# A change to a kernel

A Trainium2 kernel in Tile for eight cores. Each change is traced through the code before it is run; then its result is given, and at the end why.

## The inputs

From the reference program:

~~~python
kernel_name = 'mk_pixart_seq_d2_seqx_r4_8d52cf'
~~~

The reference program's inputs, by name, type and shape, before any split over the cores:

~~~text
x: bfloat16 [2, 1024, 256]
ctx_1024: bfloat16 [2, 154, 256]
cond_1024: bfloat16 [2, 256]
L0_xcond_Wq: bfloat16 [256, 256]
L0_xcond_bq: bfloat16 [256]
L0_xcond_Wkv: bfloat16 [256, 512]
L0_xcond_bkv: bfloat16 [512]
L0_xcond_Wp: bfloat16 [256, 256]
L0_xcond_bp: bfloat16 [256]
L0_xcond_Wss_q: bfloat16 [256, 512]
L0_xcond_bss_q: bfloat16 [512]
L0_xcond_Wss_kv: bfloat16 [256, 512]
L0_xcond_bss_kv: bfloat16 [512]
L1_xcond_ln_gamma: bfloat16 [256]
L1_xcond_ln_beta: bfloat16 [256]
L1_xcond_Wq: bfloat16 [256, 256]
L1_xcond_Wk: bfloat16 [256, 256]
L1_xcond_Wv: bfloat16 [256, 256]
L1_xcond_router_W: bfloat16 [768, 3]
L1_xcond_router_b: bfloat16 [3]
L1_xcond_e_w1: bfloat16 [3, 768, 512]
L1_xcond_e_b1: bfloat16 [3, 512]
L1_xcond_e_w2: bfloat16 [3, 512, 256]
L1_xcond_e_b2: bfloat16 [3, 256]
L1_xcond_gate_w1: bfloat16 [768, 256]
L1_xcond_gate_b1: bfloat16 [256]
L1_xcond_gate_w2: bfloat16 [256, 256]
L1_xcond_gate_b2: bfloat16 [256]
L1_xcond_out_w: bfloat16 [256, 256]
L1_xcond_out_b: bfloat16 [256]
~~~

## The kernel

This version passes the check below. Parts that the changes do not touch are left out, as marked.

~~~python
from contextlib import ExitStack
from concourse import bass, mybir
from concourse.libnrt import get_dma_mask_from_physical, ArmIdentity
from concourse.replica_groups import logical_to_physical_core_id
BF = mybir.dt.bfloat16
F32 = mybir.dt.float32
ACT = mybir.ActivationFunctionType
ALU = mybir.AluOpType
AX = mybir.AxisListType
EPS = 1e-5
NK, NR, HK = 154, 26, 77
def input_shard_spec():
    return {
        "x": ("core_a", ("core_b", "hbm"), None),
        "ctx_1024": ("core_a", None, None),
        "cond_1024": ("core_a", None),
    }
def kernel(tc, ins, outs):
    nc = tc.nc
    out = outs[0]
    x_d = ins["x"][0]
    ctx_d = ins["ctx_1024"][0]
    cond_d = ins["cond_1024"]
    I0 = {k[len("L0_xcond_"):]: v for k, v in ins.items() if k.startswith("L0_xcond_")}
    I1 = {k[len("L1_xcond_"):]: v for k, v in ins.items() if k.startswith("L1_xcond_")}
    with ExitStack() as es:
        cp = es.enter_context(tc.sbuf_pool(name="const", bufs=1))
        wk = es.enter_context(tc.sbuf_pool(name="work", bufs=2))
        pp = es.enter_context(tc.psum_pool(name="ps", bufs=3))
        def ct(shape, dt, name):
            return cp.tile(shape, dt, name=name)
        def pmm(shape, dt=F32):
            return pp.tile(shape, dt, name="mm", tag="mm", bufs=5)
        def psc():
            return pp.tile([128, 4, 128], F32, name="sc", tag="sc", bufs=3)
        V, A, P, T = nc.vector, nc.scalar, nc.gpsimd, nc.tensor
        def rows(v, n):
            return v.rearrange("(r c) -> r c", c=128)
        xt = ct([128, 2, 256], BF, "xt")
        ctx = ct([HK, 2, 256], BF, "ctx")
        rowsA = ct([10, 128], BF, "rowsA")
        rowsB = ct([20, 128], BF, "rowsB")
        brow = ct([128, 1920], BF, "brow")
        rW = ct([128, 6, 3], BF, "rW")
        WA = ct([128, 4096], BF, "WA")
        P.dma_start(out=rowsA[0:2, :], in_=rows(cond_d[0], 2))
        P.dma_start(out=rowsA[6:10, :], in_=rows(I0["bss_kv"], 4))
        nc.sync.dma_start(out=ctx[:], in_=ctx_d.rearrange("(p j) c -> p j c", j=2))
        nc.sync.dma_start(out=xt[:], in_=x_d.rearrange("(t p) c -> p t c", p=128))
        def wload(src, name, kt, n, at=None):
            t = ct([128, kt, n], BF, name) if at is None else WA[:, at:at + kt * n].rearrange("p (k n) -> p k n", k=kt)
            nc.sync.dma_start(out=t if at is not None else t[:], in_=src.rearrange("(k p) n -> p k n", p=128))
            return t
        def rload(t, r, v, n):
            nc.sync.dma_start(out=t[r:r + n, :], in_=rows(v, n))
        def brload(c, v, eng=None):
            (eng or nc.sync).dma_start(out=brow[0:1, c:c + v.shape[0]], in_=v.rearrange("(o n) -> o n", o=1))
        ident = ct([128, 128], BF, "ident")
# ... lines 59 to 61 left out
        ones = ct([128, 128], BF, "ones")
# ... lines 63 to 80 left out
        V.memset(ebase[:], 2.718281828459045)
        rload(rowsA, 2, I0["bss_q"], 4)
        Wsskv = wload(I0["Wss_kv"], "Wsskv", 2, 512, 0)
        Wkv = wload(I0["Wkv"], "Wkv", 2, 512, 2048)
        Wssq = wload(I0["Wss_q"], "Wssq", 2, 512, 1024)
        rload(rowsB, 0, I0["bq"], 2)
        Wq0 = wload(I0["Wq"], "Wq0", 2, 256, 3072)
        Wk1 = wload(I1["Wk"], "Wk1", 2, 256, 3584)
        brload(1664, I0["bkv"][256:512])
        Wq1 = wload(I1["Wq"], "Wq1", 2, 256)
        Wv1 = wload(I1["Wv"], "Wv1", 2, 256)
        Wp = wload(I0["Wp"], "Wp", 2, 256)
        Gw1 = wload(I1["gate_w1"], "Gw1", 6, 256)
        brload(1024, I0["bp"])
        rload(rowsB, 2, I1["ln_gamma"], 2)
        W1 = [wload(I1["e_w1"][0], "W1_0", 6, 512)]
        rload(rowsB, 4, I1["ln_beta"], 2)
        rload(rowsB, 6, I1["gate_b1"], 2)
        nc.sync.dma_start(out=rowsB[8:20, :], in_=I1["e_b1"].rearrange("e (r c) -> (e r) c", c=128))
        W1.append(wload(I1["e_w1"][1], "W1_1", 6, 512))
        nc.sync.dma_start(out=rW[:], in_=I1["router_W"].rearrange("(k p) n -> p k n", p=128))
        W1.append(wload(I1["e_w1"][2], "W1_2", 6, 512))
        Gw2 = wload(I1["gate_w2"], "Gw2", 2, 256)
        W2 = ct([128, 12, 256], BF, "W2")
        nc.sync.dma_start(out=W2[:], in_=I1["e_w2"].rearrange("e (k p) n -> p (e k) n", p=128))
        Wo = wload(I1["out_w"], "Wo", 2, 256)
        P.affine_select(out=ident[:], in_=ident[:], pattern=[[-1, 128]], compare_op=ALU.is_equal, fill=0.0, base=0, channel_multiplier=1)
        P.affine_select(out=mask8[:], in_=mask8[:], pattern=[[-16, 8]], compare_op=ALU.is_ge, fill=0.0, base=0, channel_multiplier=1)
        mhalf = ct([128, 2], F32, "mhalf")
        P.memset(mhalf[:], -0.5)
        P.affine_select(out=mask8[:], in_=mask8[:], pattern=[[16, 8]], compare_op=ALU.is_ge, fill=0.0, base=15, channel_multiplier=-1)
        P.affine_select(out=blk[:], in_=blk[:], pattern=[[-32, 4]], compare_op=ALU.is_ge, fill=0.0, base=0, channel_multiplier=1)
        P.affine_select(out=blk[:], in_=blk[:], pattern=[[32, 4]], compare_op=ALU.is_ge, fill=0.0, base=NR - 1, channel_multiplier=-1)
        xkvR = ct([128, 2, 4, 32], BF, "xkvR")
        P.memset(xkvR[:], 0.0)
        krem = ct([128, 2, 8, 32], BF, "krem")
        vrem = ct([128, 4, 4, 17], BF, "vrem")
        P.memset(krem[:], 0.0)
        fl = [None]
        def fill(n, w=256):
            if fl[0] is None:
                fl[0] = pp.tile([128, 512], F32, name="fl", tag="sc", bufs=3)
            for _ in range(n):
                T.matmul(fl[0][:, 0:w], lhsT=ones[:], rhs=zt[:, 0:w], start=True, stop=True)
        def ln_stat(src, i, mv, n):
            V.bn_stats(out=st9[:n, i, 0:6], in_=src)
            V.bn_aggr(out=mv, in_=st9[:n, i, :])
        def ln_apply(dst, src, mv, rs, i, n):
            V.tensor_scalar(out=dst, in0=src, scalar1=mv[:n, i, 0:1], scalar2=rs[:n, i:i + 1], op0=ALU.subtract, op1=ALU.mult)
        mask128 = ct([128, 8, 128], BF, "mask128")
        kT = ct([128, 2, NK], BF, "kT")
        km = ct([128, 2, 8, 128], BF, "km")
        def mk_mask(j):
            if j < 4:
                A.activation(mask128[:, j, :], ones[:], ACT.Copy, scale=mask8[:, j:j + 1])
            else:
                P.tensor_scalar(out=mask128[:, j, :], in0=ones[:], scalar1=mask8[:, j:j + 1], scalar2=1.0, op0=ALU.mult, op1=ALU.mult)
        def mk_km(hg):
            m, q = hg // 2, hg % 2
            V.tensor_tensor(out=km[:, m, q * 4:q * 4 + 4, :], in0=kT[:, m, 0:128].unsqueeze(1).to_broadcast([128, 4, 128]), in1=mask128[:, q * 4:q * 4 + 4, :], op=ALU.mult)
# ... lines 141 to 155 left out
        qT = ct([128, 2, 256], BF, "qT")
        def mod_mm(W):
            pss = pmm([128, 4])
            for m in range(4):
                for k in range(2):
                    T.matmul(pss[:, m:m + 1], lhsT=W[:, k, m * 128:(m + 1) * 128], rhs=su[:, k:k + 1], start=(k == 0), stop=(k == 1))
            return pss
        def mod_add(w, pss):
            V.scalar_tensor_tensor(out=ss[:, w, :], in0=pss[:], scalar=0.5, in1=colsA[:, 2 + w * 4:6 + w * 4], op0=ALU.mult, op1=ALU.add)
        def front():
# ... lines 166 to 217 left out
            pX = [pp.tile([128, 256], BF, name="pX", tag="sc", bufs=3) for _ in range(2)]
# ... lines 219 to 228 left out
            fill(1)
            pQ = [pmm([128, 256]) for _ in range(2)]
            for m in range(2):
                for k in range(2):
                    T.matmul(pQ[m][:], lhsT=Wq0[:, k, m * 128:(m + 1) * 128], rhs=xqT[:, k, :], start=(k == 0), stop=(k == 1))
            V.tensor_scalar(out=qT[:, 0, :], in0=pQ[0][:], scalar1=colsB[:, 0:1], scalar2=None, op0=ALU.add)
            A.activation(qT[:, 1, :], pQ[1][:], ACT.Identity, bias=colsB[:, 1:2])
            pV = pmm([128, 256])
            for k in range(2):
                T.matmul(pV[:], lhsT=xkvT[:, k, 0:128], rhs=Wkv[:, k, 256:512], start=(k == 0), stop=False)
            T.matmul(pV[:], lhsT=ones[:], rhs=brow[:, 1664:1920], start=False, stop=True)
            A.copy(vext[:, :, 0:16], pV[:].rearrange("p (h d) -> p h d", d=16))
            for m in range(2):
                P.tensor_tensor(out=krem[:, m, :, 0:NR], in0=kT[:, m, 128:NK].unsqueeze(1).to_broadcast([128, 8, NR]), in1=mask8[:].unsqueeze(2).to_broadcast([128, 8, NR]), op=ALU.mult)
            P.tensor_copy(vrem[:, :, :, 16], blk[:].unsqueeze(1).to_broadcast([128, 4, 4]))
            P.tensor_copy(anch[:], colsA[:, 0:2])
            brload(1536, I1["router_b"], P)
            brload(768, I1["gate_b2"], P)
            brload(0, I1["e_b2"].rearrange("e h -> (e h)"), P)
            brload(1280, I1["out_b"], P)
            fl[0] = None
        ops = []
        NOW = {"T": 16.5, "A": 17.0, "V": 16.45, "P": 18.7}
        class Bank:
            def __init__(self, shape, dt=F32, tag="mm"):
                self.shape, self.dt, self.tag, self.tile, self.left, self.end = shape, dt, tag, None, 0, 0.0
            def __getitem__(self, key):
                if self.tile is None:
                    self.tile = pp.tile(self.shape, self.dt, name="b" + self.tag, tag=self.tag, bufs=SLOTS[self.tag])
                return self.tile[key]
        SLOTS = {"sc": 3, "mm": 5}
        class Op:
            pass
        def op(eng, dur, fn, deps=(), banks=(), rel=0.0):
            o = Op()
            o.eng, o.dur, o.fn, o.deps, o.banks, o.rel, o.end, o.prio = eng, dur / 1000, fn, [d for d in deps if d], list(banks), rel, None, 0.0
            for b in o.banks:
                b.left += 1
            ops.append(o)
            return o
        def lat(a, b):
            if a.eng == b.eng:
                return 0.13 if a.eng in "VP" else (0.0 if a.eng == "T" else 0.08)
            return 0.17
        def schedule():
            for o in reversed(ops):
                o.prio += o.dur
                for d in o.deps:
                    d.prio = max(d.prio, o.prio + lat(d, o))
            free, used, todo, order = dict(NOW), {"sc": [], "mm": []}, list(ops), []
            live = {"sc": 0, "mm": 0}
            freed = {"sc": [0.0] * 3, "mm": [0.0] * 5}
            opened = set()
            while todo:
                best = {}
                for o in todo:
                    if any(d.end is None for d in o.deps):
                        continue
                    st = max([free[o.eng], o.rel] + [d.end + lat(d, o) for d in o.deps])
                    ok = True
                    for b in o.banks:
                        if b not in opened:
                            if not freed[b.tag]:
                                ok = False
                                break
                            st = max(st, min(freed[b.tag]) + 0.17)
                    if ok:
                        best.setdefault(o.eng, []).append((st, o))
                pick = None
                for eng, c in best.items():
                    st, o = min(c, key=lambda x: x[0])
                    for st2, o2 in sorted(c, key=lambda x: -x[1].prio):
                        if o2.prio > o.prio + 0.3 and st2 < st + 0.7 * o.dur or st2 <= st + 0.05 and o2.prio > o.prio:
                            st, o = st2, o2
                            break
                    if pick is None or st < pick[0]:
                        pick = (st, o)
                st, o = pick
                o.end = st + o.dur
                free[o.eng] = o.end
                for b in o.banks:
                    if b not in opened:
                        opened.add(b)
                        freed[b.tag].remove(min(freed[b.tag]))
                    b.left -= 1
                    b.end = max(b.end, o.end)
                    if b.left == 0:
                        freed[b.tag].append(b.end)
                todo.remove(o)
                order.append((st, len(order), o))
            for _, _, o in sorted(order, key=lambda x: x[:2]):
                o.fn()
        def mmv(out, l, r, start, stop):
            T.matmul(out, lhsT=l, rhs=r, start=start, stop=stop, skip_group_check=True)
        C = 0.52
        PT = ct([128, 2, 16, 128], BF, "PT")
        PR = ct([128, 2, 4, 128], BF, "PR")
        K1T = ct([128, 2, NK], BF, "K1T")
        WqT = ct([128, 2, 2, 128], BF, "WqT")
        G = ct([128, 2, NK], BF, "G")
        V1 = ct([HK, 2, 256], BF, "V1")
        hb = ct([128, 14], BF, "hb")
        hbF = ct([128, 14], F32, "hbF")
        nxT = ct([128, 2, 256], BF, "nxT")
        x1 = ct([128, 2, 256], F32, "x1")
        OT = ct([128, 2, 256], BF, "OT")
        evT = ct([128, 2, 256], BF, "evT")
        pr = ct([128, 2, 3], F32, "pr")
        hT = ct([128, 2, 14, 128], BF, "hT")
        g = ct([128, 2, 256], F32, "g")
        tg = ct([128, 2, 256], F32, "tg")
        mine = [ct([128, 256], BF, f"mine{t}") for t in range(2)]
        toks = [slice(0, 128), slice(128, 256)]
        pO = [Bank([128, 16, 17]) for _ in range(2)]
        kmo = [None] + [op("V", 335, lambda hg=hg: mk_km(hg)) for hg in range(1, 4)]
        bV2 = Bank([128, 256])
        def f_v2():
            for k in range(2):
                mmv(bV2[:], xkvR[:, k, :, :], Wkv[:, k, 256:512], k == 0, False)
            mmv(bV2[:], ones[:], brow[:, 1664:1920], False, True)
        def f_vrem():
            V.tensor_tensor(out=vrem[:, :, :, 0:16], in0=bV2[:].rearrange("p (g j d) -> p g j d", g=4, j=4), in1=blk[:].unsqueeze(1).unsqueeze(3).to_broadcast([128, 4, 4, 16]), op=ALU.mult)
        v2o = op("T", 400, f_v2, banks=[bV2])
        vrem_o = op("V", 335, f_vrem, [v2o], [bV2])
        pvs = [None, None]
        prev_s = prev_e = None
        for i in range(10):
            t, hg = i // 5, i % 5
            b = Bank([128, 4, 128], tag="sc")
            def f_s(b=b, t=t, hg=hg):
                for j in range(4):
                    if hg < 4:
                        mmv(b[:, j, :], km[:, hg // 2, (hg % 2) * 4 + j, :], qT[:, hg // 2, toks[t]], True, True)
                    else:
                        mmv(b[:, j, :], krem[:, j // 2, (j % 2) * 4:(j % 2) * 4 + 4, :], qT[:, j // 2, toks[t]], True, True)
            def f_e(b=b, t=t, hg=hg):
                A.activation(PT[:, t, hg * 4:hg * 4 + 4, :] if hg < 4 else PR[:, t], b[:], ACT.Exp, scale=0.25)
            def f_pv(t=t, hg=hg):
                for j in range(4):
                    if hg < 4:
                        h = hg * 4 + j
                        mmv(pO[t][:, h, :], PT[:, t, h, :], vext[:, h, :], h == 0, False)
                    else:
                        mmv(pO[t][:, j * 4:j * 4 + 4, :], PR[:, t, j, :], vrem[:, j], False, j == 3)
            so = op("T", 270, f_s, [prev_s, kmo[hg] if hg < 4 else None], [b])
            eo = op("A", 478, f_e, [so, prev_e], [b])
            pvs[t] = op("T", 75 if hg < 4 else 145, f_pv, [eo, pvs[t], vrem_o if hg == 4 else None], [pO[t]])
# ... lines 376 to 379 left out
        def f_k1():
            for m in range(2):
                for k in range(2):
                    mmv(bK1[:, m, :], Wk1[:, k, m * 128:(m + 1) * 128], ctxT[:, k, :], k == 0, k == 1)
        def f_w():
            for h in range(2):
                for f in range(2):
                    T.transpose(bW[:, h, f, :], Wq1[:, f, h * 128:(h + 1) * 128], ident[:])
        def f_g():
            for f in range(2):
                for h in range(2):
                    mmv(bG[:, f, :], WqT[:, h, f, :], K1T[:, h, :], h == 0, h == 1)
        def f_v1(j):
            for k in range(2):
                mmv(bV1[j][:HK], ctxT[:, k, j * HK:(j + 1) * HK], Wv1[:, k, :], k == 0, k == 1)
        o = op("T", 320, f_k1, banks=[bK1])
        k1o = op("V", 385, lambda: V.tensor_copy(K1T[:], bK1[:]), [o], [bK1])
        o = op("T", 266, f_w, banks=[bW])
        wqo = op("V", 331, lambda: V.tensor_copy(WqT[:], bW[:]), [o], [bW])
        o = op("T", 320, f_g, [k1o, wqo], [bG])
        go = op("V", 385, lambda: V.tensor_scalar(out=G[:], in0=bG[:], scalar1=1.0 / 16, scalar2=None, op0=ALU.mult), [o], [bG])
# ... lines 401 to 403 left out
            v1o.append(op("V", 331, lambda j=j: V.tensor_copy(V1[:, j, :], bV1[j][:HK]), [o], [bV1[j]]))
        o = op("T", 30, lambda: T.transpose(bB[:], rowsB[:], ident[0:20, 0:20]), banks=[bB], rel=20.6)
        cbo = op("V", 85, lambda: V.tensor_copy(colsB[:, 2:20], bB[:, 2:20]), [o], [bB])
        def w1(i, k):
            if i < 2:
                return Gw1[:, k, i * 128:(i + 1) * 128]
            return W1[(i - 2) // 4][:, k, ((i - 2) % 4) * 128:((i - 2) % 4 + 1) * 128]
        WREL = [19.6, 22.6, 24.0, 25.2]
        HREL = [22.6, 24.0, 25.2, 25.2]
        bA = Bank([128, 14])
        bH = Bank([14, 128], BF)
        def f_anch(r):
            for i in r:
                for k in range(2):
                    T.matmul(bA[:, i:i + 1], lhsT=w1(i, 4 + k), rhs=anch[:, k:k + 1], start=(k == 0), stop=(k == 1))
        o = None
        for q, r in enumerate((range(2), range(2, 6), range(6, 10), range(10, 14))):
            o = op("T", 52 * len(r), lambda r=r: f_anch(r), [o], [bA], rel=WREL[q])
        o = hbfo = op("V", 83, lambda: V.tensor_tensor(out=hbF[:], in0=bA[:], in1=colsB[:, 6:20], op=ALU.add), [o, cbo], [bA])
        o = op("P", 130, lambda: P.tensor_copy(hb[:], hbF[:]), [o])
        o = op("T", 70, lambda: T.transpose(bH[:], hb[:], ident[:]), [o], [bH])
        hbo = op("V", 131, lambda: V.tensor_copy(hbT[0:14, :], bH[:]), [o], [bH])
        nxo, evo, x1o, exps = [None] * 2, [None] * 2, [None] * 2, [None] * 2
        def post(t):
            tok = toks[t]
            rD = wk.tile([128, 16], F32, name="rD")
            O = wk.tile([128, 256], BF, name="O")
            mv = wk.tile([128, 1, 2], F32, name="mvn")
            rs = wk.tile([128, 1], F32, name="rsn")
            n1 = wk.tile([128, 256], BF, name="n1")
            nm = wk.tile([128, 1], F32, name="nm")
            P1 = wk.tile([128, NK], BF, name="P1")
            d1 = wk.tile([128, 1], F32, name="d1")
            P1T = wk.tile([HK, 2, 128], BF, name="P1T")
            px, bT = Bank([128, 256]), Bank([128, 2, 128], BF)
            bN = [Bank([128, 128], BF) for _ in range(2)]
            bS, bP = Bank([128, NK]), Bank([128, 2, 128], BF)
            bE = [Bank([128, 128]) for _ in range(2)]
            o = op("V", 165, lambda: V.reciprocal(rD[:], pO[t][:, :, 16]), [pvs[t]], [pO[t]])
            oo = op("V", 335, lambda: V.tensor_tensor(out=O[:].rearrange("p (h d) -> p h d", d=16), in0=pO[t][:, :, 0:16], in1=rD[:].unsqueeze(2).to_broadcast([128, 16, 16]), op=ALU.mult), [o], [pO[t]])
            def f_x():
                mmv(px[:], ident[:], xt[:, t, :], True, False)
                mmv(px[:], ones[:], brow[:, 1024:1280], False, False)
            xo = op("T", 266, f_x, [o], [px], rel=20.0)
            def f_t(src, dst):
                for m in range(2):
                    T.transpose(dst[:, m, :], src[:, m * 128:(m + 1) * 128], ident[:])
            o = op("T", 133, lambda: f_t(O, bT), [oo], [bT])
            o = op("V", 198, lambda: V.tensor_copy(OT[:, :, tok], bT[:]), [o], [bT])
            def f_wp():
                for k in range(2):
                    mmv(px[:], OT[:, k, tok], Wp[:, k, :], False, k == 1)
            o = op("T", 266, f_wp, [o, xo], [px])
            st = op("V", 331, lambda: V.bn_stats(out=st9[:, 4 + t, 0:6], in_=px[:]), [o], [px])
            ag = op("V", 78, lambda: V.bn_aggr(out=mv[:, 0, :], in_=st9[:, 4 + t, :]), [st])
            po = op("P", 505, lambda: P.tensor_tensor(out=rs[:], in0=mv[:, :, 1], in1=mhalf[:, 0:1], op=ALU.pow), [ag])
            x1o[t] = op("A", 264, lambda: A.copy(x1[:, t, :], px[:]), [st], [px])
            o = op("V", 323, lambda: ln_apply(n1[:], x1[:, t, :], mv, rs, 0, 128), [po, x1o[t]])
            n0 = op("T", 66, lambda: T.transpose(bN[0][:], n1[:, 0:128], ident[:]), [o], [bN[0]])
            n1o = op("T", 66, lambda: T.transpose(bN[1][:], n1[:, 128:256], ident[:]), [o], [bN[1]])
            a = op("V", 252, lambda: V.tensor_scalar(out=nxT[:, 0, tok], in0=bN[0][:], scalar1=colsB[:, 2:3], scalar2=colsB[:, 4:5], op0=ALU.mult, op1=ALU.add), [n0, cbo], [bN[0]])
            b = op("A", 344, lambda: A.activation(nxT[:, 1, tok], bN[1][:], ACT.Identity, scale=colsB[:, 3:4], bias=colsB[:, 5:6]), [n1o, cbo], [bN[1]])
            nxo[t] = [a, b]
            def f_s():
                for k in range(2):
                    mmv(bS[:], nxT[:, k, tok], G[:, k, :], k == 0, k == 1)
            o = op("T", 160, f_s, [a, b, go], [bS])
            o = op("V", 225, lambda: V.tensor_reduce(out=nm[:], in_=bS[:], axis=AX.X, op=ALU.max, negate=True), [o], [bS])
            exps[t] = o = op("A", 366, lambda: A.activation(P1[:], bS[:], ACT.Exp, bias=nm[:], accum_out=d1[:]), [o], [bS])
            o = op("V", 75, lambda: V.reciprocal(d1[:], d1[:]), [o])
            o = op("V", 169, lambda: V.tensor_scalar(out=P1[:], in0=P1[:], scalar1=d1[:], scalar2=None, op0=ALU.mult), [o])
            def f_p():
                for j in range(2):
                    T.transpose(bP[:HK, j, :], P1[:, j * HK:(j + 1) * HK], ident[:])
            o = op("T", 133, f_p, [o], [bP])
            po = op("V", 198, lambda: V.tensor_copy(P1T[:], bP[:HK]), [o], [bP])
            def f_ev(m):
                for j in range(2):
                    mmv(bE[m][:], V1[:, j, m * 128:(m + 1) * 128], P1T[:, j, :], j == 0, j == 1)
            e0 = op("T", 133, lambda: f_ev(0), [po] + v1o, [bE[0]])
            e1 = op("T", 133, lambda: f_ev(1), [po] + v1o, [bE[1]])
            evo[t] = [op("V", 198, lambda: V.tensor_copy(evT[:, 0, tok], bE[0][:]), [e0], [bE[0]]),
                      op("A", 158, lambda: A.copy(evT[:, 1, tok], bE[1][:]), [e1], [bE[1]])]
        post(0)
        post(1)
        swo = op("A", 1283, lambda: None, [exps[0], exps[1]])
        def comb(k, tok):
            return nxT[:, k, tok] if k < 2 else evT[:, k - 2, tok]
        pro = [None, None]
        def router(t):
            tok = toks[t]
            bR = Bank([128, 3])
            nm = wk.tile([128, 1], F32, name="nmr")
            z = wk.tile([128, 3], F32, name="zr")
            ez = wk.tile([128, 3], F32, name="ez")
            d = wk.tile([128, 1], F32, name="dr")
            def f_r():
                T.matmul(bR[:], lhsT=ones[:], rhs=brow[:, 1536:1539], start=True, stop=False)
                for k in range(2):
                    T.matmul(bR[:], lhsT=anch[:, k:k + 1].to_broadcast([128, 128]), rhs=rW[:, 4 + k, :], start=False, stop=False)
                for k in range(4):
                    T.matmul(bR[:], lhsT=comb(k, tok), rhs=rW[:, k, :], start=False, stop=(k == 3))
            o = op("T", 180, f_r, evo[t] + nxo[t], [bR], rel=25.5)
            o = op("V", 68, lambda: V.tensor_reduce(out=nm[:], in_=bR[:], axis=AX.X, op=ALU.max), [o], [bR])
            o = op("V", 128, lambda: V.tensor_scalar(out=z[:], in0=bR[:], scalar1=nm[:], scalar2=None, op0=ALU.subtract), [o], [bR])
            o = op("P", 824, lambda: P.tensor_tensor(out=ez[:], in0=ebase[:], in1=z[:], op=ALU.pow), [o])
            o = op("V", 72, lambda: V.tensor_reduce(out=d[:], in_=ez[:], axis=AX.X, op=ALU.add), [o])
            o = op("V", 75, lambda: V.reciprocal(d[:], d[:]), [o])
            pro[t] = op("V", 131, lambda: V.tensor_scalar(out=pr[:, t, :], in0=ez[:], scalar1=d[:], scalar2=None, op0=ALU.mult), [o])
        hto = {}
        ACTB = {(0, 1), (0, 2), (1, 1), (1, 0), (1, 2)}
        prev_o = prev_c = prev_a = None
        for t in range(2):
            router(t)
            for b in range(4):
                n = 4 if b < 3 else 2
                bh = Bank([128, 4, 128], tag="sc")
                def f_o(bh=bh, t=t, b=b, n=n):
                    for j in range(n):
                        for k in range(2):
                            mmv(bh[:, j, :], w1(b * 4 + j, k), comb(k, toks[t]), j == 0 and k == 0, False)
                byact = (t, b) in ACTB
                def f_c(bh=bh, t=t, b=b, n=n, byact=byact):
                    if not byact:
                        mmv(bh[:, 0:n, :], hbT[:], ident[:, b * 4:b * 4 + n].unsqueeze(2).to_broadcast([128, n, 128]), False, False)
                    for j in range(n):
                        for k in range(2, 4):
                            mmv(bh[:, j, :], w1(b * 4 + j, k), comb(k, toks[t]), False, j == n - 1 and k == 3)
                def f_a(bh=bh, t=t, b=b, n=n, byact=byact):
                    if byact:
                        for j in range(n):
                            A.activation(hT[:, t, b * 4 + j, :], bh[:, j, :], ACT.Silu, bias=hbF[:, b * 4 + j:b * 4 + j + 1])
                        return
                    A.activation(hT[:, t, b * 4:b * 4 + n, :], bh[:, 0:n, :], ACT.Silu)
                prev_o = op("T", n * 133, f_o, nxo[t] + [prev_o], [bh], rel=HREL[b])
                prev_c = op("T", n * (133 if byact else 200), f_c, evo[t] + [prev_o, prev_c, None if byact else hbo], [bh], rel=HREL[b])
                prev_a = hto[t, b] = op("A", n * 251 if byact else (478 if n == 4 else 264), f_a, [prev_c, prev_a, swo, hbfo if byact else None], [bh])
        def second(t):
            bg, bt, bo = Bank([128, 256]), Bank([128, 2, 128], BF), Bank([128, 256])
            def f_g():
                mmv(bg[:], ones[:], brow[:, 768:1024], True, False)
                for k in range(2):
                    mmv(bg[:], hT[:, t, k, :], Gw2[:, k, :], False, k == 1)
            o = op("T", 400, f_g, [hto[t, 0]], [bg], rel=27.5)
            o = op("A", 264, lambda: A.activation(tg[:, t, :], bg[:], ACT.Tanh, scale=0.5), [o], [bg])
            gob = op("P", 363, lambda: P.tensor_scalar(out=g[:, t, :], in0=tg[:, t, :], scalar1=0.5, scalar2=0.5, op0=ALU.mult, op1=ALU.add), [o])
            acc = [wk.tile([128, 256], F32 if e < 2 else BF, name=f"acc{e}") for e in range(3)]
            prev = None
            for e in range(3):
                be = Bank([128, 256])
                def f_e(be=be, e=e, ks=range(4)):
                    for k in ks:
                        if k == 0:
                            mmv(be[:], ones[:], brow[:, e * 256:(e + 1) * 256], True, False)
                        mmv(be[:], hT[:, t, 2 + 4 * e + k, :], W2[:, 4 * e + k, :], False, k == 3)
                def f_acc(be=be, e=e):
                    if e == 0:
                        V.tensor_scalar(out=acc[e][:], in0=be[:], scalar1=pr[:, t, 0:1], scalar2=None, op0=ALU.mult)
                    else:
                        V.scalar_tensor_tensor(out=acc[e][:], in0=be[:], scalar=pr[:, t, e:e + 1], in1=acc[e - 1][:], op0=ALU.mult, op1=ALU.add)
                o = op("T", 400, lambda f=f_e: f(ks=range(2)), [hto[t, e]], [be], rel=30.0)
                o = op("T", 266, lambda f=f_e: f(ks=range(2, 4)), [hto[t, e + 1], o], [be])
                prev = op("V", 396, f_acc, [o, prev, pro[t]], [be])
            def f_t():
                for m in range(2):
                    T.transpose(bt[:, m, :], acc[2][:, m * 128:(m + 1) * 128], ident[:])
            o = op("T", 133, f_t, [prev], [bt])
            rT = wk.tile([128, 2, 128], BF, name="rT")
            r = op("V", 198, lambda: V.tensor_copy(rT[:], bt[:]), [o], [bt])
            b0 = op("T", 133, lambda: mmv(bo[:], ones[:], brow[:, 1280:1536], True, False), [prev], [bo])
            def f_po():
                for k in range(2):
                    mmv(bo[:], rT[:, k, :], Wo[:, k, :], False, k == 1)
            o = op("T", 266, f_po, [r, b0], [bo], rel=30.6)
            y = wk.tile([128, 256], F32, name="y")
            o = op("V", 335, lambda: V.tensor_tensor(out=y[:], in0=bo[:], in1=g[:, t, :], op=ALU.mult), [o, gob], [bo])
            o = op("V", 335, lambda: V.tensor_tensor(out=mine[t][:], in0=y[:], in1=x1[:, t, :], op=ALU.add), [o, x1o[t]])
            o.prio = 2.5 if t == 0 else 0.0
        second(0)
        second(1)
        E = mybir.EngineType
        with tc.manual_schedule(engines={E.PE, E.Activation, E.DVE, E.Pool}):
            front()
            schedule()
        every = [WA[:, t * 2048:t * 2048 + 2048].rearrange("p (r c) -> p r c", r=8) for t in range(2)]
        with tc.collective(replica_groups=[list(range(8))], shared_outs=every, sems=2) as cc:
            for arm in tc.SwitchCoreId([mybir.EngineType.Pool], n=256):
                base = arm.logical - arm.logical % 8
                rank = arm.logical % 8
                phys = lambda r: logical_to_physical_core_id(base + r, arm.node_id_4)
                if rank:
                    dst = ArmIdentity(phys(0), n=128).pa
                    for t in range(2):
                        cc.remote_dma(every[t][:, rank, :], mine[t][:], remote_sem=cc.sems[t], pid=dst.pnc, routing_id=dst.rid, dma_engine_mask=get_dma_mask_from_physical(int(arm) % 128, phys(0)))
                else:
                    cc.wait_entry_barrier(synchronizes=every)
# ... lines 600 to 607 left out
~~~

## The check

Each version is built for the chip and then run in the instruction-level simulator with its race detector on. The run must end, and the outputs must be finite and agree with the reference within bounds. A version can fail by a data race, a semaphore race, a deadlock, NaN or inf, wrong values, a read of memory that it has not written, or a refusal by the build. The simulator fills memory that was never written with NaN and refuses most reads of bytes that still belong to an earlier tile. Tile gives a tile its slot at its first write; tiles of one tag take their slots in the order in which the code first writes them, while other ready work may be reordered; a deadlock over slots is found when the kernel is built.

## Change 1, to the kernel above

~~~diff
--- before.py
+++ after.py
@@ -1,3 +1,4 @@
+import random
 from contextlib import ExitStack
 from concourse import bass, mybir
 from concourse.libnrt import get_dma_mask_from_physical, ArmIdentity
@@ -8,6 +9,8 @@
 ALU = mybir.AluOpType
 AX = mybir.AxisListType
 EPS = 1e-5
+PLAN = (0, 0.0, 0.3)
+FLAG = lambda v: v > 0
 NK, NR, HK = 154, 26, 77
 def input_shard_spec():
     return {
@@ -40,7 +43,10 @@
         ctx = ct([HK, 2, 256], BF, "ctx")
         rowsA = ct([10, 128], BF, "rowsA")
         rowsB = ct([20, 128], BF, "rowsB")
-        brow = ct([128, 1920], BF, "brow")
+        brow = ct([128, 768], BF, "brow")
+        eb2 = ct([128, 768], BF, "eb2")
+        gb2 = ct([128, 256], BF, "gb2")
+        ob = ct([128, 256], BF, "ob")
         rW = ct([128, 6, 3], BF, "rW")
         WA = ct([128, 4096], BF, "WA")
         P.dma_start(out=rowsA[0:2, :], in_=rows(cond_d[0], 2))
@@ -86,12 +92,12 @@
         rload(rowsB, 0, I0["bq"], 2)
         Wq0 = wload(I0["Wq"], "Wq0", 2, 256, 3072)
         Wk1 = wload(I1["Wk"], "Wk1", 2, 256, 3584)
-        brload(1664, I0["bkv"][256:512])
+        brload(512, I0["bkv"][256:512])
         Wq1 = wload(I1["Wq"], "Wq1", 2, 256)
         Wv1 = wload(I1["Wv"], "Wv1", 2, 256)
         Wp = wload(I0["Wp"], "Wp", 2, 256)
         Gw1 = wload(I1["gate_w1"], "Gw1", 6, 256)
-        brload(1024, I0["bp"])
+        brload(0, I0["bp"])
         rload(rowsB, 2, I1["ln_gamma"], 2)
         W1 = [wload(I1["e_w1"][0], "W1_0", 6, 512)]
         rload(rowsB, 4, I1["ln_beta"], 2)
@@ -101,9 +107,13 @@
         nc.sync.dma_start(out=rW[:], in_=I1["router_W"].rearrange("(k p) n -> p k n", p=128))
         W1.append(wload(I1["e_w1"][2], "W1_2", 6, 512))
         Gw2 = wload(I1["gate_w2"], "Gw2", 2, 256)
+        bc = lambda v, n: v.rearrange("(o n) -> o n", o=1).to_broadcast([128, n])
+        nc.sync.dma_start(out=gb2[:], in_=bc(I1["gate_b2"], 256))
         W2 = ct([128, 12, 256], BF, "W2")
         nc.sync.dma_start(out=W2[:], in_=I1["e_w2"].rearrange("e (k p) n -> p (e k) n", p=128))
+        nc.sync.dma_start(out=eb2[:], in_=bc(I1["e_b2"].rearrange("e h -> (e h)"), 768))
         Wo = wload(I1["out_w"], "Wo", 2, 256)
+        nc.sync.dma_start(out=ob[:], in_=bc(I1["out_b"], 256))
         P.affine_select(out=ident[:], in_=ident[:], pattern=[[-1, 128]], compare_op=ALU.is_equal, fill=0.0, base=0, channel_multiplier=1)
         P.affine_select(out=mask8[:], in_=mask8[:], pattern=[[-16, 8]], compare_op=ALU.is_ge, fill=0.0, base=0, channel_multiplier=1)
         mhalf = ct([128, 2], F32, "mhalf")
@@ -236,18 +246,15 @@
             pV = pmm([128, 256])
             for k in range(2):
                 T.matmul(pV[:], lhsT=xkvT[:, k, 0:128], rhs=Wkv[:, k, 256:512], start=(k == 0), stop=False)
-            T.matmul(pV[:], lhsT=ones[:], rhs=brow[:, 1664:1920], start=False, stop=True)
+            T.matmul(pV[:], lhsT=ones[:], rhs=brow[:, 512:768], start=False, stop=True)
             A.copy(vext[:, :, 0:16], pV[:].rearrange("p (h d) -> p h d", d=16))
             for m in range(2):
                 P.tensor_tensor(out=krem[:, m, :, 0:NR], in0=kT[:, m, 128:NK].unsqueeze(1).to_broadcast([128, 8, NR]), in1=mask8[:].unsqueeze(2).to_broadcast([128, 8, NR]), op=ALU.mult)
             P.tensor_copy(vrem[:, :, :, 16], blk[:].unsqueeze(1).to_broadcast([128, 4, 4]))
             P.tensor_copy(anch[:], colsA[:, 0:2])
-            brload(1536, I1["router_b"], P)
-            brload(768, I1["gate_b2"], P)
-            brload(0, I1["e_b2"].rearrange("e h -> (e h)"), P)
-            brload(1280, I1["out_b"], P)
+            brload(256, I1["router_b"], P)
             fl[0] = None
-        ops = []
+        ops, sinks = [], []
         NOW = {"T": 16.5, "A": 17.0, "V": 16.45, "P": 18.7}
         class Bank:
             def __init__(self, shape, dt=F32, tag="mm"):
@@ -268,41 +275,56 @@
             return o
         def lat(a, b):
             if a.eng == b.eng:
-                return 0.13 if a.eng in "VP" else (0.0 if a.eng == "T" else 0.08)
-            return 0.17
-        def schedule():
+                return {"V": 0.128, "P": 0.128, "T": 0.0, "A": 0.1}[a.eng]
+            return 0.2 if a.eng == "T" else 0.18 if b.eng == "T" else 0.145
+        def plan(seed, noise, look):
+            rng = random.Random(seed)
+            for o in ops:
+                o.pr, o.end, o.p2 = o.prio, None, 0.0
             for o in reversed(ops):
-                o.prio += o.dur
+                o.pr += o.dur
                 for d in o.deps:
-                    d.prio = max(d.prio, o.prio + lat(d, o))
-            free, used, todo, order = dict(NOW), {"sc": [], "mm": []}, list(ops), []
-            live = {"sc": 0, "mm": 0}
+                    d.pr = max(d.pr, o.pr + lat(d, o))
+            for o in ops:
+                o.pr += noise * rng.gauss(0, 1)
+            left, bend = {}, {}
+            for o in ops:
+                for b in o.banks:
+                    left[b] = left.get(b, 0) + 1
+            free, todo, order = dict(NOW), list(ops), []
             freed = {"sc": [0.0] * 3, "mm": [0.0] * 5}
             opened = set()
             while todo:
                 best = {}
                 for o in todo:
-                    if any(d.end is None for d in o.deps):
+                    st = max(free[o.eng], o.rel)
+                    for d in o.deps:
+                        if d.end is None:
+                            st = None
+                            break
+                        st = max(st, d.end + lat(d, o))
+                    if st is None:
                         continue
-                    st = max([free[o.eng], o.rel] + [d.end + lat(d, o) for d in o.deps])
                     ok = True
                     for b in o.banks:
                         if b not in opened:
                             if not freed[b.tag]:
                                 ok = False
                                 break
-                            st = max(st, min(freed[b.tag]) + 0.17)
+                            st = max(st, min(freed[b.tag]) + 0.2)
                     if ok:
                         best.setdefault(o.eng, []).append((st, o))
                 pick = None
                 for eng, c in best.items():
                     st, o = min(c, key=lambda x: x[0])
-                    for st2, o2 in sorted(c, key=lambda x: -x[1].prio):
-                        if o2.prio > o.prio + 0.3 and st2 < st + 0.7 * o.dur or st2 <= st + 0.05 and o2.prio > o.prio:
+                    for st2, o2 in sorted(c, key=lambda x: -x[1].pr):
+                        if o2.pr > o.pr + 0.3 and st2 < st + look * o.dur or st2 <= st + 0.05 and o2.pr > o.pr:
                             st, o = st2, o2
                             break
                     if pick is None or st < pick[0]:
                         pick = (st, o)
+                if pick is None:
+                    return None
                 st, o = pick
                 o.end = st + o.dur
                 free[o.eng] = o.end
@@ -310,19 +332,25 @@
                     if b not in opened:
                         opened.add(b)
                         freed[b.tag].remove(min(freed[b.tag]))
-                    b.left -= 1
-                    b.end = max(b.end, o.end)
-                    if b.left == 0:
-                        freed[b.tag].append(b.end)
+                    left[b] -= 1
+                    bend[b] = max(bend.get(b, 0.0), o.end)
+                    if left[b] == 0:
+                        freed[b.tag].append(bend[b])
                 todo.remove(o)
                 order.append((st, len(order), o))
-            for _, _, o in sorted(order, key=lambda x: x[:2]):
+            order.sort(key=lambda x: x[:2])
+            return order, [o.end for o in sinks]
+        def schedule():
+            for _, _, o in plan(*PLAN)[0]:
                 o.fn()
         def mmv(out, l, r, start, stop):
             T.matmul(out, lhsT=l, rhs=r, start=start, stop=stop, skip_group_check=True)
         C = 0.52
         PT = ct([128, 2, 16, 128], BF, "PT")
         PR = ct([128, 2, 4, 128], BF, "PR")
+        okf = ct([128, 2, 32], BF, "okf")
+        bad = ct([1, 1], mybir.dt.int32, "bad")
+        cnt = ct([1, 1], F32, "cnt")
         K1T = ct([128, 2, NK], BF, "K1T")
         WqT = ct([128, 2, 2, 128], BF, "WqT")
         G = ct([128, 2, NK], BF, "G")
@@ -345,22 +373,28 @@
         def f_v2():
             for k in range(2):
                 mmv(bV2[:], xkvR[:, k, :, :], Wkv[:, k, 256:512], k == 0, False)
-            mmv(bV2[:], ones[:], brow[:, 1664:1920], False, True)
+            mmv(bV2[:], ones[:], brow[:, 512:768], False, True)
         def f_vrem():
             V.tensor_tensor(out=vrem[:, :, :, 0:16], in0=bV2[:].rearrange("p (g j d) -> p g j d", g=4, j=4), in1=blk[:].unsqueeze(1).unsqueeze(3).to_broadcast([128, 4, 4, 16]), op=ALU.mult)
         v2o = op("T", 400, f_v2, banks=[bV2])
         vrem_o = op("V", 335, f_vrem, [v2o], [bV2])
+        safe = [None]
         pvs = [None, None]
         prev_s = prev_e = None
         for i in range(10):
             t, hg = i // 5, i % 5
             b = Bank([128, 4, 128], tag="sc")
             def f_s(b=b, t=t, hg=hg):
+                last = safe[0] is None
                 for j in range(4):
                     if hg < 4:
-                        mmv(b[:, j, :], km[:, hg // 2, (hg % 2) * 4 + j, :], qT[:, hg // 2, toks[t]], True, True)
+                        mmv(b[:, j, :], km[:, hg // 2, (hg % 2) * 4 + j, :], qT[:, hg // 2, toks[t]], True, last)
+                        row = ident[:, hg * 4 + j:hg * 4 + j + 1].to_broadcast([128, 128])
                     else:
-                        mmv(b[:, j, :], krem[:, j // 2, (j % 2) * 4:(j % 2) * 4 + 4, :], qT[:, j // 2, toks[t]], True, True)
+                        mmv(b[:, j, :], krem[:, j // 2, (j % 2) * 4:(j % 2) * 4 + 4, :], qT[:, j // 2, toks[t]], True, last)
+                        row = ident[:, j * 4:j * 4 + 4].unsqueeze(2).to_broadcast([128, 4, 32])
+                    if not last:
+                        mmv(b[:, j, :], row, safe[0][:, t, :], False, True)
             def f_e(b=b, t=t, hg=hg):
                 A.activation(PT[:, t, hg * 4:hg * 4 + 4, :] if hg < 4 else PR[:, t], b[:], ACT.Exp, scale=0.25)
             def f_pv(t=t, hg=hg):
@@ -424,6 +458,7 @@
         o = op("T", 70, lambda: T.transpose(bH[:], hb[:], ident[:]), [o], [bH])
         hbo = op("V", 131, lambda: V.tensor_copy(hbT[0:14, :], bH[:]), [o], [bH])
         nxo, evo, x1o, exps = [None] * 2, [None] * 2, [None] * 2, [None] * 2
+        oks = []
         def post(t):
             tok = toks[t]
             rD = wk.tile([128, 16], F32, name="rD")
@@ -440,10 +475,12 @@
             bS, bP = Bank([128, NK]), Bank([128, 2, 128], BF)
             bE = [Bank([128, 128]) for _ in range(2)]
             o = op("V", 165, lambda: V.reciprocal(rD[:], pO[t][:, :, 16]), [pvs[t]], [pO[t]])
+            oks.append(op("P", 130, lambda: P.tensor_scalar(out=okf[:, t, 0:16], in0=rD[:], scalar1=1e-30, scalar2=None, op0=ALU.is_ge), [o]))
+            oks.append(op("P", 130, lambda: P.tensor_scalar(out=okf[:, t, 16:32], in0=rD[:], scalar1=1e30, scalar2=None, op0=ALU.is_le), [o]))
             oo = op("V", 335, lambda: V.tensor_tensor(out=O[:].rearrange("p (h d) -> p h d", d=16), in0=pO[t][:, :, 0:16], in1=rD[:].unsqueeze(2).to_broadcast([128, 16, 16]), op=ALU.mult), [o], [pO[t]])
             def f_x():
                 mmv(px[:], ident[:], xt[:, t, :], True, False)
-                mmv(px[:], ones[:], brow[:, 1024:1280], False, False)
+                mmv(px[:], ones[:], brow[:, 0:256], False, False)
             xo = op("T", 266, f_x, [o], [px], rel=20.0)
             def f_t(src, dst):
                 for m in range(2):
@@ -486,6 +523,11 @@
                       op("A", 158, lambda: A.copy(evT[:, 1, tok], bE[1][:]), [e1], [bE[1]])]
         post(0)
         post(1)
+        bF = Bank([1, 64])
+        o = op("T", 60, lambda: mmv(bF[:], ones[:, 0:1], okf[:].rearrange("p a b -> p (a b)"), True, True), oks, [bF])
+        o = op("V", 130, lambda: V.tensor_reduce(out=cnt[:], in_=bF[:], axis=AX.X, op=ALU.add), [o], [bF])
+        o = op("V", 70, lambda: V.tensor_scalar(out=bad[:], in0=cnt[:], scalar1=8191.5, scalar2=None, op0=ALU.is_lt), [o])
+        o.prio = 9.0
         swo = op("A", 1283, lambda: None, [exps[0], exps[1]])
         def comb(k, tok):
             return nxT[:, k, tok] if k < 2 else evT[:, k - 2, tok]
@@ -498,7 +540,7 @@
             ez = wk.tile([128, 3], F32, name="ez")
             d = wk.tile([128, 1], F32, name="dr")
             def f_r():
-                T.matmul(bR[:], lhsT=ones[:], rhs=brow[:, 1536:1539], start=True, stop=False)
+                T.matmul(bR[:], lhsT=ones[:], rhs=brow[:, 256:259], start=True, stop=False)
                 for k in range(2):
                     T.matmul(bR[:], lhsT=anch[:, k:k + 1].to_broadcast([128, 128]), rhs=rW[:, 4 + k, :], start=False, stop=False)
                 for k in range(4):
@@ -538,30 +580,41 @@
                 prev_o = op("T", n * 133, f_o, nxo[t] + [prev_o], [bh], rel=HREL[b])
                 prev_c = op("T", n * (133 if byact else 200), f_c, evo[t] + [prev_o, prev_c, None if byact else hbo], [bh], rel=HREL[b])
                 prev_a = hto[t, b] = op("A", n * 251 if byact else (478 if n == 4 else 264), f_a, [prev_c, prev_a, swo, hbfo if byact else None], [bh])
+        zg = ct([128, 2, 256], F32, "zg")
+        xg = ct([128, 2, 256], F32, "xg")
         def second(t):
             bg, bt, bo = Bank([128, 256]), Bank([128, 2, 128], BF), Bank([128, 256])
             def f_g():
-                mmv(bg[:], ones[:], brow[:, 768:1024], True, False)
-                for k in range(2):
-                    mmv(bg[:], hT[:, t, k, :], Gw2[:, k, :], False, k == 1)
-            o = op("T", 400, f_g, [hto[t, 0]], [bg], rel=27.5)
-            o = op("A", 264, lambda: A.activation(tg[:, t, :], bg[:], ACT.Tanh, scale=0.5), [o], [bg])
+                for k in range(2):
+                    mmv(bg[:], hT[:, t, k, :], Gw2[:, k, :], k == 0, k == 1)
+            o = op("T", 266, f_g, [hto[t, 0]], [bg], rel=27.5)
+            o = op("V", 335, lambda: V.tensor_tensor(out=zg[:, t, :], in0=bg[:], in1=gb2[:], op=ALU.add), [o], [bg])
+            o = op("A", 306, lambda: A.activation(tg[:, t, :], zg[:, t, :], ACT.Tanh, scale=0.5), [o])
             gob = op("P", 363, lambda: P.tensor_scalar(out=g[:, t, :], in0=tg[:, t, :], scalar1=0.5, scalar2=0.5, op0=ALU.mult, op1=ALU.add), [o])
+            og = wk.tile([128, 256], F32, name="og")
+            o = op("P", 600, lambda: P.tensor_tensor(out=og[:], in0=g[:, t, :], in1=ob[:], op=ALU.mult), [gob], rel=31.0)
+            xgo = op("P", 600, lambda: P.tensor_tensor(out=xg[:, t, :], in0=og[:], in1=x1[:, t, :], op=ALU.add), [o, x1o[t]])
+            bm = [wk.tile([128, 256], F32, name=f"bm{e}") for e in range(3)]
+            bt_ = [wk.tile([128, 256], F32, name=f"bt{e}") for e in range(3)]
+            o = None
+            for e in range(3):
+                def f_bm(e=e):
+                    if e == 0:
+                        P.tensor_scalar(out=bm[0][:], in0=eb2[:, 0:256], scalar1=pr[:, t, 0:1], scalar2=1.0, op0=ALU.mult, op1=ALU.mult)
+                    else:
+                        P.tensor_scalar(out=bt_[e][:], in0=eb2[:, e * 256:(e + 1) * 256], scalar1=pr[:, t, e:e + 1], scalar2=1.0, op0=ALU.mult, op1=ALU.mult)
+                        P.tensor_tensor(out=bm[e][:], in0=bt_[e][:], in1=bm[e - 1][:], op=ALU.add)
+                o = op("P", 363 if e == 0 else 963, f_bm, [o, pro[t]], rel=29.5)
             acc = [wk.tile([128, 256], F32 if e < 2 else BF, name=f"acc{e}") for e in range(3)]
-            prev = None
+            prev = o
             for e in range(3):
                 be = Bank([128, 256])
                 def f_e(be=be, e=e, ks=range(4)):
                     for k in ks:
-                        if k == 0:
-                            mmv(be[:], ones[:], brow[:, e * 256:(e + 1) * 256], True, False)
-                        mmv(be[:], hT[:, t, 2 + 4 * e + k, :], W2[:, 4 * e + k, :], False, k == 3)
+                        mmv(be[:], hT[:, t, 2 + 4 * e + k, :], W2[:, 4 * e + k, :], k == 0, k == 3)
                 def f_acc(be=be, e=e):
-                    if e == 0:
-                        V.tensor_scalar(out=acc[e][:], in0=be[:], scalar1=pr[:, t, 0:1], scalar2=None, op0=ALU.mult)
-                    else:
-                        V.scalar_tensor_tensor(out=acc[e][:], in0=be[:], scalar=pr[:, t, e:e + 1], in1=acc[e - 1][:], op0=ALU.mult, op1=ALU.add)
-                o = op("T", 400, lambda f=f_e: f(ks=range(2)), [hto[t, e]], [be], rel=30.0)
+                    V.scalar_tensor_tensor(out=acc[e][:], in0=be[:], scalar=pr[:, t, e:e + 1], in1=(acc[e - 1] if e else bm[2])[:], op0=ALU.mult, op1=ALU.add)
+                o = op("T", 266, lambda f=f_e: f(ks=range(2)), [hto[t, e]], [be], rel=28.5)
                 o = op("T", 266, lambda f=f_e: f(ks=range(2, 4)), [hto[t, e + 1], o], [be])
                 prev = op("V", 396, f_acc, [o, prev, pro[t]], [be])
             def f_t():
@@ -570,21 +623,44 @@
             o = op("T", 133, f_t, [prev], [bt])
             rT = wk.tile([128, 2, 128], BF, name="rT")
             r = op("V", 198, lambda: V.tensor_copy(rT[:], bt[:]), [o], [bt])
-            b0 = op("T", 133, lambda: mmv(bo[:], ones[:], brow[:, 1280:1536], True, False), [prev], [bo])
             def f_po():
                 for k in range(2):
-                    mmv(bo[:], rT[:, k, :], Wo[:, k, :], False, k == 1)
-            o = op("T", 266, f_po, [r, b0], [bo], rel=30.6)
+                    mmv(bo[:], rT[:, k, :], Wo[:, k, :], k == 0, k == 1)
+            o = op("T", 266, f_po, [r], [bo], rel=30.6)
             y = wk.tile([128, 256], F32, name="y")
             o = op("V", 335, lambda: V.tensor_tensor(out=y[:], in0=bo[:], in1=g[:, t, :], op=ALU.mult), [o, gob], [bo])
-            o = op("V", 335, lambda: V.tensor_tensor(out=mine[t][:], in0=y[:], in1=x1[:, t, :], op=ALU.add), [o, x1o[t]])
+            def f_y():
+                eng, dst = (P, mine[t]) if safe[0] is not None else (V, mine[t])
+                eng.tensor_tensor(out=dst[:], in0=y[:], in1=xg[:, t, :], op=ALU.add)
+            o = op("V", 335, f_y, [o, xgo])
             o.prio = 2.5 if t == 0 else 0.0
+            sinks.append(o)
         second(0)
         second(1)
         E = mybir.EngineType
         with tc.manual_schedule(engines={E.PE, E.Activation, E.DVE, E.Pool}):
             front()
             schedule()
+            flag = nc.values_load(bad[0:1, 0:1], engines=(E.PE, E.Activation, E.DVE, E.Pool), min_val=0, max_val=1)
+        with tc.If(FLAG(flag), preferred_fallthrough_block=False):
+            nmx = ct([128, 2, 16], BF, "nmx")
+            nmT = ct([128, 2, 128], BF, "nmT")
+            V.memset(nmT[:], 0.0)
+            for t in range(2):
+                for h in range(16):
+                    bM = pmm([128, NK])
+                    mmv(bM[:, 0:128], qT[:, h // 8, toks[t]], km[:, h // 8, h % 8, :], True, True)
+                    mmv(bM[:, 128:NK], qT[:, h // 8, toks[t]], krem[:, h // 8, h % 8, 0:NR], True, True)
+                    V.tensor_reduce(out=nmx[:, t, h:h + 1], in_=bM[:], axis=AX.X, op=ALU.max, negate=True)
+                bT = pmm([16, 128], BF)
+                T.transpose(bT[:], nmx[:, t, :], ident[:])
+                V.tensor_copy(nmT[0:16, t, :], bT[:])
+            safe[0] = nmT
+            for o in ops:
+                for b in o.banks:
+                    b.tile = None
+            for o in ops:
+                o.fn()
         every = [WA[:, t * 2048:t * 2048 + 2048].rearrange("p (r c) -> p r c", r=8) for t in range(2)]
         with tc.collective(replica_groups=[list(range(8))], shared_outs=every, sems=2) as cc:
             for arm in tc.SwitchCoreId([mybir.EngineType.Pool], n=256):
~~~

### Trace

1. Hunks in order.
- `PLAN` and `FLAG` are new names.
- `brow` shrinks from 1920 to 768 columns. `eb2`, `gb2` and `ob` are new BF tiles, filled by broadcast DMAs on `nc.sync`.
- bkv moves to columns 512:768, bp to 0:256 and router_b to 256:259.
- `plan` replaces the body of `schedule`, with new latencies and look-ahead 0.3.
- `okf`, `bad` and `cnt` are new.
- `f_s` gains a second matmul when `safe[0]` is set.
- `post` gains two Pool comparisons; after `post(1)` come bank `bF` and a count.
- `second` moves three biases off TensorE, using `zg`, `xg`, `og`, `bm` and `bt_`.
- `values_load` and a `tc.If` that replays `ops` are new.

2. Does any `brow` reader keep an old column? The readers are `pV` and `f_v2` at 512:768, `f_x` at 0:256 and `f_r` at 256:259. The writers are `brload(512, ...)` with 256 elements, `brload(0, I0["bp"])` with 256 and `brload(256, I1["router_b"], P)` with 3. The ranges are disjoint and agree. The old 768, 0 and 1280 readers are all removed. Rows 1 to 127 must be zero for `ones.T @ brow`; that fill is in lines left out, which the diff leaves unchanged.

3. The new broadcast loads: `bc(v, n)` gives [1, n] broadcast to [128, n], and each destination has 128 rows of n. A DMA source may repeat. HWDGE cannot cast, but the same queue already fills BF tiles from `bp`, `e_b1` and `e_w2`. The four bias loads themselves were formerly on `P`, which could cast. Could they be fp32? `router_b` stays on `P`, but `cond_d` and `bss_kv` are also on `P` while sibling `bss_q` goes by sync, so `P` was a queue choice. No printed line gives these biases another dtype.

4. Algebra in `second`. The old acc was sum pr_e*(be_e+b_e). Now `bm[0]`=pr0*b0, `bm[1]`=pr1*b1+bm0, `bm[2]`=pr2*b2+bm1; acc0 = be0*pr0+bm2, acc1 and acc2 add the rest. This is equal. Output: old (bo+ob)*g+x1; new bo*g + (g*ob+x1), equal. Gate: zg = bg+gb2, then tanh(0.5*zg), equal.

5. PSUM flags after the removed bias matmuls. For `be`, the first op covers k=0,1 with start at k=0; the second covers k=2,3 with start False. `bg` and `bo` start at k=0. Each has its own bank tile, so no other start clears its bits. [128,256] fp32 is 1024 bytes, within 2 KiB.

6. Dependencies of new ops, since program order comes from the planner. `zg` follows the f_g matmul; tanh follows `zg`; `og` follows `gob`; `xg` follows `og` and `x1o[t]`; `f_bm` follows `pro[t]`; acc0 has `prev = o`, the last `f_bm`; the final add has `xgo`. `f_e` at e=0 reads hT 2,3 (block 0) then 4,5 (block 1), matching `hto[t, 0]` and `hto[t, 1]`; e=2 reads 10,11 (block 2) and 12,13 (block 3). All reads follow writes.

7. The planner. Every op that first opens a bank is on T, whose start times only grow, so the sorted order keeps openings in planned order. A dependant starts at or after `d.end`, so sorting keeps producer first. Closers append `bend[b]`, and a reuse starts at least 0.2 later. Could `plan` return None, making `plan(*PLAN)[0]` an exception? That needs all banks of a tag open (five mm or three sc) with every closer needing another. `px` is one candidate: `f_x` opens it early, and `f_wp` waits for `bT`. Both `px`, both `pO` and one other leave one slot; `bA` waits on `bB`. `xo` depends on the reciprocal of `pO[t]`, and then `oo` releases `pO[t]` without a new bank. `bA` is open from 19.6 to about 25.2 waiting only for time and `cbo`. Five permanently blocked banks are not exhibited, though the full timing cannot be replayed here because it is long.

8. Flag computation. `okf` [128,2,32]: columns 0:16 and 16:32 are written for t=0 and t=1, and `oks` has those four ops before `bF`. The ones-matmul over 128 rows gives 64 sums of 128, total 8192 when all is well; 8192 < 8191.5 is false, so `bad` = 0. Inputs to `P` are SBUF, legal since GpSimd cannot touch PSUM. `bF` is read by V. A NaN reciprocal fails both compares and sets the flag. The Trainium skill does not say whether a Pool `tensor_scalar` may omit its second op; the first compare is itself complete.

9. `values_load` sits after `schedule()`, so `bad` is written in code order before it. It loads PE, Activation, DVE and Pool. Does the branch use another engine? The replayed `ops` use only T, V, A and P; the DMAs are outside `ops`, not replayed. The printed setup before the replay uses T and V.

10. Slots in the replay, in creation order with `b.tile = None`. `bV2` opens and closes; `pO[0]` and `pO[1]` stay; `bK1`, `bW`, `bG` and `bV1` come while two are held; `bA` and `bH` follow. In `post(0)`: `pO[0]` closes at `oo`, then `px`, `bT`, `bN` twice, at most four held with `pO[1]`. Then `bF`, `bR`, `bg`, `be`, `bt`, `bo` are short. Five mm slots suffice. The sc banks open and close one at a time. The 32 `bM` tiles each end at their reduce.

11. Replay contents. `row` for head h is column h of `ident` broadcast, so the product is nmT[h, q] in every key row; h = hg*4+j matches `km[:, h // 8, h % 8, :]`. For hg=4, j covers heads 4j to 4j+3, 32 columns each. Each j's pair of matmuls finishes before the next start clears bits, so the data stays. `bM` is 154 fp32 = 616 bytes, two complete groups on disjoint columns. `nmx` is a BF output of a max reduce: could a low-precision check refuse it? A max accumulates no sum, and no printed line shows such a check on max. `bT` is [16,128] BF from a [128,16] BF input, with matching dtype. `nmT` is memset before rows 0:16 are copied.

12. Memory reuse: `every` aliases `WA`, and the replay rereads `Wkv` and `Wk1` there. The collective comes after the `If`, and rank 0 calls `wait_entry_barrier(synchronizes=every)`. `mine[t]` is written by V normally and by P in the replay; both writes precede the remote DMA in code order, through tracked tiles. `wk` tiles have two slots per name and are created exactly twice, so replay writes land in live tiles. `bt_[0]` is never written or read.

13. Space: `brow` frees 2304 bytes; `eb2`, `gb2`, `ob` add 2560, `zg`+`xg` 4096, `og` 2048, `bm` 6144, `bt_` at most 6144, `nmT`+`nmx` 576 and `okf` 128. Growth is near 19 KiB per partition. The printed large tiles (`WA` 8 KiB, `W1` 18 KiB, `PT` 8 KiB, `hT` 7 KiB, `W2` 6 KiB and others) stay far below 208 KiB.

14. Weighing: no certain fault appears. The residual risks are builder acceptance of the BF max reduce, the `If` with tiles first written inside it, and a planner dead end. The riskiest new access is the flag read and the replay over live tiles; `o = op("V", 70, ...)` on `bad` ahead of `values_load`, and step 10's slot count, close it. The forecast is a pass.

Verdict before the run: it passes the check (chance of passing: 77 in 100).

### Result

The version was refused by the build.

~~~text
AssertionError: matmul: the stationary operand (lhsT) lowers to [[128, 128], [1, 4], [0, 32]], which must be a [K, M] pattern with exactly one free dimension (got 3 dims including the partition dim); slice or rearrange lhsT so its free dims merge (the compiler back end: "RHS AP can only have one free dimension")
~~~

## Trying a fix

The message refuses a stationary operand with pattern `[[128, 128], [1, 4], [0, 32]]`: 128 partitions, then four columns at step 1, each repeated 32 times at step 0. Only `row = ident[:, j * 4:j * 4 + 4].unsqueeze(2).to_broadcast([128, 4, 32])` in `f_s` has this shape. It reaches `mmv` as lhsT when `hg` is 4 and `safe[0]` is set, so in the replay alone. Steps 1 and 0 cannot merge into one free dimension. The `row` for `hg < 4` and `anch` broadcast a single column, and slices of `krem` are contiguous, so each keeps one free dimension; the broadcast `ident` with `hbT` is a moving operand. One repair is to store the repeated columns densely. A selector tile filled once before the replay does so and keeps the product unchanged.

~~~diff
--- before.py
+++ after.py
@@ -379,5 +379,5 @@
         v2o = op("T", 400, f_v2, banks=[bV2])
         vrem_o = op("V", 335, f_vrem, [v2o], [bV2])
-        safe = [None]
+        safe = [None, None]
         pvs = [None, None]
         prev_s = prev_e = None
@@ -393,5 +393,5 @@
                     else:
                         mmv(b[:, j, :], krem[:, j // 2, (j % 2) * 4:(j % 2) * 4 + 4, :], qT[:, j // 2, toks[t]], True, last)
-                        row = ident[:, j * 4:j * 4 + 4].unsqueeze(2).to_broadcast([128, 4, 32])
+                        row = None if last else safe[1][:, j * 4:j * 4 + 4, :]
                     if not last:
                         mmv(b[:, j, :], row, safe[0][:, t, :], False, True)
@@ -656,5 +656,8 @@
                 T.transpose(bT[:], nmx[:, t, :], ident[:])
                 V.tensor_copy(nmT[0:16, t, :], bT[:])
+            sel = ct([128, 16, 32], BF, "sel")
+            V.tensor_copy(sel[:], ident[:, 0:16].unsqueeze(2).to_broadcast([128, 16, 32]))
             safe[0] = nmT
+            safe[1] = sel
             for o in ops:
                 for b in o.banks:
~~~

A slice of four rows of `sel` is 128 contiguous elements at step 1, the same form as the `krem` slice that already serves as lhsT, so it merges. The tile adds 1024 bytes per partition and is written before the replay reads it. The refusal arose in the replay, so the plan, the flag load and the `bM` reduces had already been traced. The rest of the replay, the join and the run itself remain untested, and a second fault may be hidden there. Chance of passing: 74 in 100.

The patched version passed the check.

The run confirms that the stationary operand was what the build refused and that the dense selector cures it; the patched version was not run on a chip. A pass does not show that the check's inputs made the flag take the replay, so its shifted values are not proven. The patch gives up nothing of the change: it adds one tile and one Vector copy inside the `tc.If`. No other printed place needs mending. The dense tile is one repair and not the only one that the rule allows: the message also offers to slice `lhsT`, so that each piece has one free dimension, but that was not tried.

## Why change 1 failed

The deciding rule is the one that the message itself states: a stationary operand has exactly one free dimension after its dims merge. Before the change, `f_s` passed only contiguous slices of `km` and `krem` there. The new second matmul is skipped while `safe[0]` is None, so only the body of the `tc.If` builds it, and the build traces that body whatever value the flag later takes.

On a chip. The build refuses this version, so no program exists and nothing reaches a chip.

The trace in hindsight. Step 11 went wrong. It described this operand, "For hg=4, j covers heads 4j to 4j+3, 32 columns each", and checked its values and the PSUM bits, but never whether the pattern was legal as `lhsT`. Writing out its step and count pairs would have shown two free dimensions that do not merge. The broadcast in `f_c`, `ident[:, b * 4:b * 4 + n].unsqueeze(2).to_broadcast([128, n, 128])`, stands in the moving operand, so it was no precedent.

Step 14 found no certain fault because step 11 had not tested this operand, and its list of risks leaves the operand out. Of the risks it did list, the patched version keeps the BF max reduce, the tiles first written inside the `If` and the plan, and the check passed with all three. The Pool compares with `scalar2=None`, which step 8 left open, were accepted too.

Step 7 also miscounts, without bearing on the refusal. It says that both `px`, both `pO` and one other bank leave one slot, but these are five banks and tag `mm` has five slots, so they leave none. That `plan` finds an order is shown by the patched version's pass, not by that count.

To carry over. When a change adds a matmul whose stationary operand is a broadcast or sliced view, write out its step and count pairs and check that the free dimensions merge into one, including on a branch that is normally not taken, because the build traces it too.
